# A change to a kernel

A Trainium2 kernel in Tile. Each change is traced through the code before it is run; then its result is given, and at the end why.

## The inputs

The reference program's inputs, by name, type and shape:

~~~text
L0_attn_x: float32 [2, 512, 512]
L0_attn_Wq: float32 [4096, 512]
L0_attn_Wk: float32 [1024, 512]
L0_attn_Wv: float32 [1024, 512]
L0_attn_Wo: float32 [512, 4096]
L0_attn_q_norm_w: float32 [128]
L0_attn_k_norm_w: float32 [128]
L0_ffn_gate_w: int32 [1376, 512]
L0_ffn_gate_s: float32 [1376]
L0_ffn_up_w: int32 [1376, 512]
L0_ffn_up_s: float32 [1376]
L0_ffn_down_w: int32 [512, 1376]
L0_ffn_down_s: float32 [512]
~~~

## The kernel

This version passes the check below.

~~~python
import math
from contextlib import ExitStack
import concourse.bass as bass
import concourse.tile as tile
from concourse import mybir
from concourse.bass import ts
from concourse.masks import make_identity
from concourse._compat import with_exitstack
F32 = mybir.dt.float32
I32 = mybir.dt.int32
AF = mybir.ActivationFunctionType
ALU = mybir.AluOpType
AX = mybir.AxisListType
P = 128
B, S, DM = 2, 512, 512
H, HKV, HD = 32, 8, 128
G = H // HKV
DFF = 1376
T = B * S
NT = T // P
NTB = S // P
NK = DM // P
NF = -(-DFF // P)
RMS_EPS = 1e-6
LN_EPS = 1e-5
NEG_INF = -1e30
MAX_INIT = 3e38
_START = 2 ** (-(2 ** (-(math.log2(H) - 3))))
SLOPES = [_START * _START**i for i in range(H)]
OFF = [i * (i + 1) // 2 * P for i in range(NTB)]
W = [(i + 1) * P for i in range(NTB)]
NS = OFF[-1] + W[-1]
PT_BANKS = [[0], [1, 3], [2]]
PT_OFF = {0: 0, 1: 512, 3: 896, 2: 1024}
@with_exitstack
def post_ln_block(
    ctx: ExitStack,
    tc: tile.TileContext,
    x: bass.AP,
    xt: bass.AP,
    wqt: bass.AP,
    wkt: bass.AP,
    wvt: bass.AP,
    wot: bass.AP,
    qnw: bass.AP,
    knw: bass.AP,
    gwt: bass.AP,
    gs: bass.AP,
    uwt: bass.AP,
    us: bass.AP,
    dwt: bass.AP,
    ds: bass.AP,
    out: bass.AP,
):
    nc = tc.nc
    PSUM = bass.MemoryType.PSUM
    const = ctx.enter_context(tc.tile_pool(name="const", bufs=1))
    small = ctx.enter_context(tc.tile_pool(name="small", bufs=4))
    wst = ctx.enter_context(tc.tile_pool(name="wst", bufs=2))
    ps_mm = ctx.enter_context(tc.tile_pool(name="ps_mm", bufs=2, space=PSUM))
    ps_s = ctx.enter_context(tc.tile_pool(name="ps_s", bufs=2, space=PSUM))
    ps_t = ctx.enter_context(tc.tile_pool(name="ps_t", bufs=2, space=PSUM))
    ps_o = ctx.enter_context(tc.tile_pool(name="ps_o", bufs=2, space=PSUM))
    xT = const.tile([P, NK, T], F32, tag="xT", name="xT")
    y = const.tile([P, NT, DM], F32, tag="y", name="y")
    ident = const.tile([P, P], F32, tag="ident", name="ident")
    make_identity(nc, ident)
    nhalf = const.tile([P, G + 1], F32, tag="nhalf", name="nhalf")
    nc.gpsimd.memset(nhalf, -0.5)
    rel = const.tile([P, S], F32, tag="rel", name="rel")
    nc.gpsimd.iota(
        rel,
        pattern=[[1, S]],
        base=-(S - P),
        channel_multiplier=-1,
        allow_small_or_imprecise_dtypes=True,
    )
    nc.gpsimd.affine_select(
        out=rel,
        in_=rel,
        compare_op=ALU.is_ge,
        fill=NEG_INF,
        base=S - P,
        pattern=[[-1, S]],
        channel_multiplier=1,
    )
    def rsqrt(dst, src, n):
        nc.gpsimd.tensor_tensor(dst, src, nhalf[:, :n], ALU.pow)
    def ffn_weights(fc):
        f0, fw = fc * P, min(P, DFF - fc * P)
        got = []
        for name, src in (("g", gwt), ("u", uwt)):
            wi = wst.tile([P, NK, P], I32, tag=f"w{name}i", name=f"w{name}i_{fc}")
            nc.sync.dma_start(
                wi[:, :, :fw], src[:, f0 : f0 + fw].rearrange("(kc p) f -> p kc f", p=P)
            )
            wf = wst.tile([P, NK, P], F32, tag=f"w{name}f", name=f"w{name}f_{fc}")
            nc.gpsimd.tensor_copy(wf[:, :, :fw], wi[:, :, :fw])
            got.append(wf)
        return got
    def layernorm(dst, src, name):
        stats = small.tile([P, 6], F32, tag="stats", name=f"stats_{name}")
        nc.vector.bn_stats(stats, src)
        mv = small.tile([P, 2], F32, tag="mv", name=f"mv_{name}")
        nc.vector.bn_aggr(mv, stats)
        ve = small.tile([P, 1], F32, tag="ve", name=f"ve_{name}")
        nc.vector.tensor_scalar_add(ve, mv[:, 1:2], LN_EPS)
        rstd = small.tile([P, 1], F32, tag="rstd", name=f"rstd_{name}")
        rsqrt(rstd, ve, 1)
        nc.vector.tensor_scalar(dst, src, mv[:, 0:1], rstd, ALU.subtract, ALU.mult)
    x1T = None
    def norm1(t):
        layernorm(y[:, t, :], y[:, t, :], f"a{t}")
        pt = ps_t.tile([P, NK, P], F32, tag="pt", name=f"ptx_{t}")
        for kc in range(NK):
            nc.tensor.transpose(pt[:, kc, :], y[:, t, ts(kc, P)], ident)
        nc.vector.tensor_copy(x1T[:, :, ts(t, P)], pt)
    with ExitStack() as att:
        wpool = att.enter_context(tc.tile_pool(name="wpool", bufs=2))
        qkv = att.enter_context(tc.tile_pool(name="qkv", bufs=3))
        soft = att.enter_context(tc.tile_pool(name="soft", bufs=3))
        tmp = att.enter_context(tc.tile_pool(name="tmp", bufs=2))
        def load_qkv(g):
            wq = wpool.tile([P, NK, G * HD], F32, tag="wq", name=f"wq_{g}")
            wkv = wpool.tile([P, NK, 2 * HD], F32, tag="wkv", name=f"wkv_{g}")
            nc.sync.dma_start(
                wq, wqt[:, ts(g, G * HD)].rearrange("(kc p) c -> p kc c", p=P)
            )
            for j, src in enumerate((wkt, wvt)):
                nc.sync.dma_start(
                    wkv[:, :, ts(j, HD)],
                    src[:, ts(g, HD)].rearrange("(kc p) c -> p kc c", p=P),
                )
            return wq, wkv
        def load_o(g):
            wo = wpool.tile([P, G, DM], F32, tag="wo", name=f"wo_{g}")
            nc.sync.dma_start(
                wo, wot[ts(g, G * HD), :].rearrange("(h p) c -> p h c", p=P)
            )
            return wo
        for kc in range(NK):
            nc.sync.dma_start(xT[:, kc, :], xt[ts(kc, P), :])
        w_qkv = {0: load_qkv(0)}
        qw = const.tile([P, 1], F32, tag="qw", name="qw")
        kw = const.tile([P, 1], F32, tag="kw", name="kw")
        nc.sync.dma_start(qw, qnw)
        nc.sync.dma_start(kw, knw)
        nc.vector.tensor_scalar_mul(qw, qw, 1.0 / math.sqrt(HD))
        gs_sb = const.tile([P, NF], F32, tag="gs", name="gs_sb")
        us_sb = const.tile([P, NF], F32, tag="us", name="us_sb")
        ds_sb = const.tile([P, DM], F32, tag="ds", name="ds_sb")
        w_o = {}
        tiles = {}
        def project(g, t):
            b, i = divmod(t, NTB)
            if i == 0:
                tiles[g, b] = (
                    qkv.tile([P, G, S], F32, tag="qT", name=f"qT_{g}_{b}"),
                    qkv.tile([P, S], F32, tag="kT", name=f"kT_{g}_{b}"),
                    qkv.tile([P, NTB, HD], F32, tag="v", name=f"v_{g}_{b}"),
                    qkv.tile([P, G, S], F32, tag="aT", name=f"aT_{g}_{b}"),
                )
            qT, kT, v, _ = tiles[g, b]
            wq, wkv = w_qkv[g]
            pq = ps_mm.tile([P, G, HD], F32, tag="mm", name=f"pq_{g}_{t}")
            pkv = ps_mm.tile([P, 2, HD], F32, tag="mm", name=f"pkv_{g}_{t}")
            for ps, w in ((pq, wq), (pkv, wkv)):
                for kc in range(NK):
                    nc.tensor.matmul(
                        ps.rearrange("p h d -> p (h d)"),
                        lhsT=xT[:, kc, ts(t, P)],
                        rhs=w[:, kc, :],
                        start=(kc == 0),
                        stop=(kc == NK - 1),
                    )
            sq = tmp.tile([P, G + 1, HD], F32, tag="sq", name=f"sq_{g}_{t}")
            nc.scalar.activation(sq[:, :G, :], pq, AF.Square)
            nc.scalar.activation(sq[:, G, :], pkv[:, 0, :], AF.Square)
            ms = small.tile([P, G + 1], F32, tag="ms", name=f"ms_{g}_{t}")
            nc.vector.tensor_reduce(ms, sq, AX.X, ALU.add)
            nc.vector.tensor_scalar(ms, ms, 1.0 / HD, RMS_EPS, ALU.mult, ALU.add)
            inv = small.tile([P, G + 1], F32, tag="inv", name=f"inv_{g}_{t}")
            rsqrt(inv, ms, G + 1)
            n = tmp.tile([P, G + 1, HD], F32, tag="n", name=f"n_{g}_{t}")
            nc.vector.tensor_tensor(
                n[:, :G, :], pq, inv[:, :G].unsqueeze(2).to_broadcast([P, G, HD]), ALU.mult
            )
            nc.vector.tensor_scalar_mul(n[:, G, :], pkv[:, 0, :], inv[:, G : G + 1])
            nc.scalar.copy(v[:, i, :], pkv[:, 1, :])
            ptq = ps_t.tile([P, G, P], F32, tag="pt", name=f"ptq_{g}_{t}")
            for h in range(G):
                nc.tensor.transpose(ptq[:, h, :], n[:, h, :], ident)
            nc.scalar.activation(qT[:, :, ts(i, P)], ptq, AF.Copy, scale=qw)
            ptk = ps_t.tile([P, P], F32, tag="pt", name=f"ptk_{g}_{t}")
            nc.tensor.transpose(ptk, n[:, G, :], ident)
            nc.vector.tensor_scalar_mul(kT[:, ts(i, P)], ptk, kw)
        bias = {}
        def attend1(g, b, h):
            qT, kT, _, _ = tiles[g, b]
            if b == 0:
                bh = soft.tile([P, S], F32, tag="bias", name=f"bias_{g}_{h}", bufs=5)
                nc.gpsimd.tensor_scalar(
                    bh, rel, SLOPES[g * G + h], 1.0, ALU.mult, ALU.mult
                )
                bias[h] = bh
            pr = soft.tile([P, NS], F32, tag="pr", name=f"pr_{g}_{b}_{h}")
            nmax = small.tile([P, NTB], F32, tag="nmax", name=f"nmax_{g}_{b}_{h}")
            den = small.tile([P, NTB], F32, tag="den", name=f"den_{g}_{b}_{h}")
            for i in range(NTB):
                sc = ps_s.tile([P, S], F32, tag="sc", name=f"sc_{g}_{b}_{h}_{i}")
                nc.tensor.matmul(
                    sc[:, : W[i]],
                    lhsT=qT[:, h, ts(i, P)],
                    rhs=kT[:, : W[i]],
                    start=True,
                    stop=True,
                )
                row = pr[:, OFF[i] : OFF[i] + W[i]]
                nc.vector.tensor_tensor_reduce(
                    out=row,
                    in0=sc[:, : W[i]],
                    in1=bias[h][:, S - W[i] :],
                    scale=-1.0,
                    scalar=MAX_INIT,
                    op0=ALU.add,
                    op1=ALU.min,
                    accum_out=nmax[:, i : i + 1],
                )
                nc.scalar.activation(
                    row,
                    row,
                    AF.Exp,
                    bias=nmax[:, i : i + 1],
                    scale=-1.0,
                    accum_out=den[:, i : i + 1],
                )
            rden = small.tile([P, NTB], F32, tag="rden", name=f"rden_{g}_{b}_{h}")
            nc.vector.reciprocal(rden, den)
            for i in range(NTB):
                row = pr[:, OFF[i] : OFF[i] + W[i]]
                nc.vector.tensor_scalar_mul(row, row, rden[:, i : i + 1])
            return g, b, h, pr
        def attend2(g, b, h, pr):
            _, _, v, aT = tiles[g, b]
            prT = soft.tile([P, NS], F32, tag="prT", name=f"prT_{g}_{b}_{h}")
            for n, keys in enumerate(PT_BANKS):
                base = PT_OFF[keys[0]]
                pt = ps_t.tile([P, S], F32, tag="pt", name=f"pt_{g}_{b}_{h}_{n}")
                width = 0
                for j in keys:
                    for i in range(j, NTB):
                        nc.tensor.transpose(
                            pt[:, width : width + P],
                            pr[:, OFF[i] + j * P : OFF[i] + (j + 1) * P],
                            ident,
                        )
                        width += P
                if n == 1:
                    nc.vector.tensor_copy(prT[:, base : base + width], pt[:, :width])
                else:
                    nc.scalar.copy(prT[:, base : base + width], pt[:, :width])
            po = ps_o.tile([P, S], F32, tag="po", name=f"pa_{g}_{b}_{h}")
            for j in range(NTB):
                nc.tensor.matmul(
                    po[:, j * P :],
                    lhsT=v[:, j, :],
                    rhs=prT[:, PT_OFF[j] : PT_OFF[j] + S - j * P],
                    start=(j == 0),
                    stop=(j == NTB - 1),
                )
            nc.scalar.copy(aT[:, h, :], po)
        def project_out(g, t):
            b, i = divmod(t, NTB)
            aT = tiles[g, b][3]
            po = ps_o.tile([P, DM], F32, tag="po", name=f"po_{g}_{t}")
            for h in range(G):
                nc.tensor.matmul(
                    po,
                    lhsT=aT[:, h, ts(i, P)],
                    rhs=w_o[g][:, h, :],
                    start=(h == 0),
                    stop=(h == G - 1),
                )
            nc.vector.tensor_tensor(y[:, t, :], y[:, t, :], po, ALU.add)
        for t in range(NT):
            project(0, t)
        nc.sync.dma_start(y, x.rearrange("(t p) c -> p t c", p=P))
        nc.sync.dma_start(gs_sb, gs)
        nc.sync.dma_start(us_sb, us)
        nc.sync.dma_start(ds_sb, ds.to_broadcast([P, DM]))
        pending = None
        for g in range(HKV):
            last = g == HKV - 1
            w_o[g] = load_o(g)
            if not last:
                w_qkv[g + 1] = load_qkv(g + 1)
            else:
                x1T = const.tile([P, NK, T], F32, tag="xT", name="x1T")
                ffn_w = {0: ffn_weights(0), 1: ffn_weights(1)}
            for step in range(NT):
                b, h = divmod(step, G)
                now = attend1(g, b, h)
                if pending is not None:
                    attend2(*pending)
                pending = now
                if g > 0:
                    project_out(g - 1, step)
                if not last:
                    project(g + 1, step)
                elif step >= NTB:
                    project_out(g, step - NTB)
                    norm1(step - NTB)
        attend2(*pending)
        for t in range(NTB, NT):
            project_out(HKV - 1, t)
            norm1(t)
    ffn = ctx.enter_context(tc.tile_pool(name="ffn", bufs=1))
    act = ctx.enter_context(tc.tile_pool(name="act", bufs=3))
    hT = ffn.tile([P, NF, T], F32, tag="hT", name="hT")
    wd = ffn.tile([P, NF, DM], F32, tag="wd", name="wd")
    def down_weights(fc):
        fw = min(P, DFF - fc * P)
        wi = wst.tile([P, DM], I32, tag="wdi", name=f"wdi_{fc}")
        nc.sync.dma_start(wi[:fw, :], dwt[fc * P : fc * P + fw, :])
        nc.gpsimd.tensor_copy(wd[:fw, fc, :], wi[:fw, :])
    for fc in range(NF):
        fw = min(P, DFF - fc * P)
        wg, wu = ffn_w.pop(fc)
        for b in range(B):
            pg = ps_mm.tile([P, S], F32, tag="mm", name=f"pg_{fc}_{b}")
            pu = ps_s.tile([P, S], F32, tag="sc", name=f"pu_{fc}_{b}")
            for ps, w in ((pg, wg), (pu, wu)):
                for kc in range(NK):
                    nc.tensor.matmul(
                        ps[:fw, :],
                        lhsT=w[:, kc, :fw],
                        rhs=x1T[:, kc, ts(b, S)],
                        start=(kc == 0),
                        stop=(kc == NK - 1),
                    )
            sg = act.tile([P, S], F32, tag="sg", name=f"sg_{fc}_{b}")
            gcol, ucol = gs_sb[:fw, fc : fc + 1], us_sb[:fw, fc : fc + 1]
            nc.scalar.activation(sg[:fw, :], pg[:fw, :], AF.Sigmoid, scale=gcol)
            nc.vector.scalar_tensor_tensor(
                sg[:fw, :], pg[:fw, :], gcol, sg[:fw, :], ALU.mult, ALU.mult
            )
            nc.vector.scalar_tensor_tensor(
                hT[:fw, fc, ts(b, S)], pu[:fw, :], ucol, sg[:fw, :], ALU.mult, ALU.mult
            )
        if fc + 2 < NF:
            ffn_w[fc + 2] = ffn_weights(fc + 2)
        down_weights(fc)
    for t in range(NT):
        po = ps_o.tile([P, DM], F32, tag="po", name=f"pd_{t}")
        for fc in range(NF):
            fw = min(P, DFF - fc * P)
            nc.tensor.matmul(
                po,
                lhsT=hT[:fw, fc, ts(t, P)],
                rhs=wd[:fw, fc, :],
                start=(fc == 0),
                stop=(fc == NF - 1),
            )
        z = act.tile([P, DM], F32, tag="z", name=f"z_{t}")
        nc.vector.tensor_tensor(z, po, ds_sb, ALU.mult)
        nc.gpsimd.tensor_add(z, z, y[:, t, :])
        o = act.tile([P, DM], F32, tag="o", name=f"o_{t}")
        layernorm(o, z, f"b{t}")
        nc.sync.dma_start(out[ts(t, P), :], o)
def kernel(**inputs):
    import numpy as np
    import concourse.bacc as bacc
    from concourse.bass_utils import run_bass_kernel_spmd
    a = {k: np.asarray(v) for k, v in inputs.items()}
    x = a["L0_attn_x"].reshape(T, DM)
    def columns(v):
        padded = np.zeros(NF * P, v.dtype)
        padded[:DFF] = v
        return padded.reshape(NF, P).T
    laid_out = {
        "x": x,
        "xt": x.T,
        "wqt": a["L0_attn_Wq"].T,
        "wkt": a["L0_attn_Wk"].T,
        "wvt": a["L0_attn_Wv"].T,
        "wot": a["L0_attn_Wo"].T,
        "qnw": a["L0_attn_q_norm_w"].reshape(HD, 1),
        "knw": a["L0_attn_k_norm_w"].reshape(HD, 1),
        "gwt": a["L0_ffn_gate_w"].T,
        "gs": columns(a["L0_ffn_gate_s"]),
        "uwt": a["L0_ffn_up_w"].T,
        "us": columns(a["L0_ffn_up_s"]),
        "dwt": a["L0_ffn_down_w"].T,
        "ds": a["L0_ffn_down_s"].reshape(1, DM),
    }
    nc = bacc.Bacc("TRN2", target_bir_lowering=False, num_devices=1)
    arrays, args = {}, []
    for name, v in laid_out.items():
        v = np.ascontiguousarray(v)
        arrays[f"in_{name}_dram"] = v
        args.append(
            nc.dram_tensor(
                f"in_{name}_dram", v.shape, mybir.dt.from_np(v.dtype), kind="ExternalInput"
            ).ap()
        )
    args.append(nc.dram_tensor("out_dram", (T, DM), F32, kind="ExternalOutput").ap())
    with tile.TileContext(nc) as tc:
        post_ln_block(tc, *args)
    r = run_bass_kernel_spmd(nc, [arrays], core_ids=[0])
    return r.results[0]["out_dram"].reshape(B, S, DM)
~~~

## The check

Each version is built for the chip and then run in the instruction-level simulator with its race detector on. The run must end, and the outputs must be finite and agree with the reference within bounds. A version can fail by a data race, a semaphore race, a deadlock, NaN or inf, wrong values, a read of memory that it has not written, or a refusal by the build. The simulator fills memory that was never written with NaN and refuses most reads of bytes that still belong to an earlier tile. Tile gives a tile its slot at its first write; tiles of one tag take their slots in the order in which the code first writes them, while other ready work may be reordered; a deadlock over slots is found when the kernel is built.

## Change 1, to the kernel above

~~~diff
--- before.py
+++ after.py
@@ -11,6 +11,7 @@
 AF = mybir.ActivationFunctionType
 ALU = mybir.AluOpType
 AX = mybir.AxisListType
+ENG = mybir.EngineType
 P = 128
 B, S, DM = 2, 512, 512
 H, HKV, HD = 32, 8, 128
@@ -21,17 +22,32 @@
 NTB = S // P
 NK = DM // P
 NF = -(-DFF // P)
+Q = 32
+NQ = P // Q
 RMS_EPS = 1e-6
 LN_EPS = 1e-5
 NEG_INF = -1e30
 MAX_INIT = 3e38
+LEAD = 3
 _START = 2 ** (-(2 ** (-(math.log2(H) - 3))))
 SLOPES = [_START * _START**i for i in range(H)]
-OFF = [i * (i + 1) // 2 * P for i in range(NTB)]
-W = [(i + 1) * P for i in range(NTB)]
-NS = OFF[-1] + W[-1]
-PT_BANKS = [[0], [1, 3], [2]]
-PT_OFF = {0: 0, 1: 512, 3: 896, 2: 1024}
+MM = 512 * 4 / 2.4e3
+TR = 0.107
+def merge(main, fill):
+    total_m = sum(c for c, _ in main) or 1.0
+    total_f = sum(c for c, _ in fill) or 1.0
+    i = j = 0
+    dm = df = 0.0
+    while i < len(main) or j < len(fill):
+        if j >= len(fill) or (i < len(main) and dm / total_m <= df / total_f):
+            c, f = main[i]
+            i += 1
+            dm += c
+        else:
+            c, f = fill[j]
+            j += 1
+            df += c
+        f()
 @with_exitstack
 def post_ln_block(
     ctx: ExitStack,
@@ -54,50 +70,30 @@
 ):
     nc = tc.nc
     PSUM = bass.MemoryType.PSUM
+    ctx.enter_context(
+        tc.manual_schedule(engines={ENG.PE, ENG.DVE, ENG.Activation, ENG.Pool, ENG.SP})
+    )
     const = ctx.enter_context(tc.tile_pool(name="const", bufs=1))
     small = ctx.enter_context(tc.tile_pool(name="small", bufs=4))
     wst = ctx.enter_context(tc.tile_pool(name="wst", bufs=2))
+    act = ctx.enter_context(tc.tile_pool(name="act", bufs=2))
     ps_mm = ctx.enter_context(tc.tile_pool(name="ps_mm", bufs=2, space=PSUM))
     ps_s = ctx.enter_context(tc.tile_pool(name="ps_s", bufs=2, space=PSUM))
     ps_t = ctx.enter_context(tc.tile_pool(name="ps_t", bufs=2, space=PSUM))
     ps_o = ctx.enter_context(tc.tile_pool(name="ps_o", bufs=2, space=PSUM))
-    xT = const.tile([P, NK, T], F32, tag="xT", name="xT")
     y = const.tile([P, NT, DM], F32, tag="y", name="y")
+    xts = ctx.enter_context(tc.tile_pool(name="xts", bufs=B))
+    xT = [xts.tile([P, NK, S], F32, tag="xT", name=f"xT_{b}") for b in range(B)]
+    x1T = {}
+    hT = {0: const.tile([P, NF, S], F32, tag="hT", name="hT_0")}
+    gs_sb = const.tile([P, NF], F32, tag="gs", name="gs_sb")
+    us_sb = const.tile([P, NF], F32, tag="us", name="us_sb")
+    ds_sb = const.tile([P, DM], F32, tag="ds", name="ds_sb")
     ident = const.tile([P, P], F32, tag="ident", name="ident")
-    make_identity(nc, ident)
     nhalf = const.tile([P, G + 1], F32, tag="nhalf", name="nhalf")
-    nc.gpsimd.memset(nhalf, -0.5)
     rel = const.tile([P, S], F32, tag="rel", name="rel")
-    nc.gpsimd.iota(
-        rel,
-        pattern=[[1, S]],
-        base=-(S - P),
-        channel_multiplier=-1,
-        allow_small_or_imprecise_dtypes=True,
-    )
-    nc.gpsimd.affine_select(
-        out=rel,
-        in_=rel,
-        compare_op=ALU.is_ge,
-        fill=NEG_INF,
-        base=S - P,
-        pattern=[[-1, S]],
-        channel_multiplier=1,
-    )
     def rsqrt(dst, src, n):
         nc.gpsimd.tensor_tensor(dst, src, nhalf[:, :n], ALU.pow)
-    def ffn_weights(fc):
-        f0, fw = fc * P, min(P, DFF - fc * P)
-        got = []
-        for name, src in (("g", gwt), ("u", uwt)):
-            wi = wst.tile([P, NK, P], I32, tag=f"w{name}i", name=f"w{name}i_{fc}")
-            nc.sync.dma_start(
-                wi[:, :, :fw], src[:, f0 : f0 + fw].rearrange("(kc p) f -> p kc f", p=P)
-            )
-            wf = wst.tile([P, NK, P], F32, tag=f"w{name}f", name=f"w{name}f_{fc}")
-            nc.gpsimd.tensor_copy(wf[:, :, :fw], wi[:, :, :fw])
-            got.append(wf)
-        return got
     def layernorm(dst, src, name):
         stats = small.tile([P, 6], F32, tag="stats", name=f"stats_{name}")
         nc.vector.bn_stats(stats, src)
@@ -108,263 +104,434 @@
         rstd = small.tile([P, 1], F32, tag="rstd", name=f"rstd_{name}")
         rsqrt(rstd, ve, 1)
         nc.vector.tensor_scalar(dst, src, mv[:, 0:1], rstd, ALU.subtract, ALU.mult)
-    x1T = None
+    def ffn_up(fc, b):
+        f0, fw = fc * P, min(P, DFF - fc * P)
+        got = {}
+        pieces = []
+        def load():
+            for name, src in (("g", gwt), ("u", uwt)):
+                wi = wst.tile([P, NK, P], I32, tag=f"w{name}i", name=f"w{name}i_{fc}_{b}")
+                nc.sync.dma_start(
+                    wi[:, :, :fw], src[:, f0 : f0 + fw].rearrange("(kc p) f -> p kc f", p=P)
+                )
+                wf = wst.tile([P, NK, P], F32, tag=f"w{name}f", name=f"w{name}f_{fc}_{b}")
+                nc.gpsimd.tensor_copy(wf[:, :, :fw], wi[:, :, :fw])
+                got[name] = wf
+        def mm(name, kc):
+            if kc == 0:
+                got["p" + name] = ps_mm.tile([P, S], F32, tag="mm", name=f"p{name}_{fc}_{b}")
+            nc.tensor.matmul(
+                got["p" + name][:fw, :],
+                lhsT=got[name][:, kc, :fw],
+                rhs=x1T[b][:, kc, :],
+                start=(kc == 0),
+                stop=(kc == NK - 1),
+            )
+            if kc < NK - 1:
+                return
+            if name == "g":
+                pg = got["pg"]
+                gcol = gs_sb[:fw, fc : fc + 1]
+                sg = act.tile([P, S], F32, tag="sg", name=f"sg_{fc}_{b}")
+                got["sg"] = sg
+                nc.scalar.activation(sg[:fw, :], pg[:fw, :], AF.Sigmoid, scale=gcol)
+                nc.vector.scalar_tensor_tensor(
+                    sg[:fw, :], pg[:fw, :], gcol, sg[:fw, :], ALU.mult, ALU.mult
+                )
+            else:
+                ucol = us_sb[:fw, fc : fc + 1]
+                nc.vector.scalar_tensor_tensor(
+                    hT[b][:fw, fc, :],
+                    got["pu"][:fw, :],
+                    ucol,
+                    got["sg"][:fw, :],
+                    ALU.mult,
+                    ALU.mult,
+                )
+        for name in ("g", "u"):
+            for kc in range(NK):
+                pieces.append((MM, lambda name=name, kc=kc: mm(name, kc)))
+        return load, pieces
     def norm1(t):
         layernorm(y[:, t, :], y[:, t, :], f"a{t}")
+    def x1_transpose(t):
         pt = ps_t.tile([P, NK, P], F32, tag="pt", name=f"ptx_{t}")
         for kc in range(NK):
             nc.tensor.transpose(pt[:, kc, :], y[:, t, ts(kc, P)], ident)
-        nc.vector.tensor_copy(x1T[:, :, ts(t, P)], pt)
+        b, i = divmod(t, NTB)
+        if i == 0:
+            x1T[b] = xts.tile([P, NK, S], F32, tag="xT", name=f"x1T_{b}")
+        nc.vector.tensor_copy(x1T[b][:, :, ts(i, P)], pt)
+    ups = [(fc, b) for b in range(B) for fc in range(NF)]
+    loaded = {}
+    def load_up(n):
+        if n < len(ups):
+            load, pieces = ffn_up(*ups[n])
+            load()
+            loaded[n] = pieces
+    next_up = 0
+    queue = []
+    def up_pieces(budget):
+        nonlocal next_up, queue
+        got, spent = [], 0.0
+        while spent < budget:
+            if not queue:
+                queue = loaded.pop(next_up)
+                n = next_up
+                next_up += 1
+                c0, f0 = queue[0]
+                def first(f0=f0, n=n):
+                    load_up(n + 2)
+                    f0()
+                queue[0] = (c0, first)
+            got.append(queue.pop(0))
+            spent += got[-1][0]
+        return got
     with ExitStack() as att:
+        xp = att.enter_context(tc.tile_pool(name="xp", bufs=1))
         wpool = att.enter_context(tc.tile_pool(name="wpool", bufs=2))
-        qkv = att.enter_context(tc.tile_pool(name="qkv", bufs=3))
-        soft = att.enter_context(tc.tile_pool(name="soft", bufs=3))
+        kvp = att.enter_context(tc.tile_pool(name="kvp", bufs=4))
+        qp = att.enter_context(tc.tile_pool(name="qp", bufs=LEAD + 2))
+        soft = att.enter_context(tc.tile_pool(name="soft", bufs=2))
         tmp = att.enter_context(tc.tile_pool(name="tmp", bufs=2))
-        def load_qkv(g):
+        qw = xp.tile([P, 1], F32, tag="qw", name="qw")
+        kw = xp.tile([P, 1], F32, tag="kw", name="kw")
+        w_q, w_kv, w_o, bias = {}, {}, {}, {}
+        def load_q(g, split):
             wq = wpool.tile([P, NK, G * HD], F32, tag="wq", name=f"wq_{g}")
+            w_q[g] = wq
+            src = wqt[:, ts(g, G * HD)].rearrange("(kc p) c -> p kc c", p=P)
+            if split:
+                for kc in range(NK):
+                    nc.sync.dma_start(wq[:, kc, :], src[:, kc, :])
+                    nc.sync.dma_start(xT[0][:, kc, :], xt[ts(kc, P), :S])
+            else:
+                nc.sync.dma_start(wq, src)
+        def load_kv(g):
             wkv = wpool.tile([P, NK, 2 * HD], F32, tag="wkv", name=f"wkv_{g}")
-            nc.sync.dma_start(
-                wq, wqt[:, ts(g, G * HD)].rearrange("(kc p) c -> p kc c", p=P)
-            )
+            w_kv[g] = wkv
             for j, src in enumerate((wkt, wvt)):
                 nc.sync.dma_start(
                     wkv[:, :, ts(j, HD)],
                     src[:, ts(g, HD)].rearrange("(kc p) c -> p kc c", p=P),
                 )
-            return wq, wkv
         def load_o(g):
             wo = wpool.tile([P, G, DM], F32, tag="wo", name=f"wo_{g}")
-            nc.sync.dma_start(
-                wo, wot[ts(g, G * HD), :].rearrange("(h p) c -> p h c", p=P)
-            )
-            return wo
-        for kc in range(NK):
-            nc.sync.dma_start(xT[:, kc, :], xt[ts(kc, P), :])
-        w_qkv = {0: load_qkv(0)}
-        qw = const.tile([P, 1], F32, tag="qw", name="qw")
-        kw = const.tile([P, 1], F32, tag="kw", name="kw")
+            w_o[g] = wo
+            nc.sync.dma_start(wo, wot[ts(g, G * HD), :].rearrange("(h p) c -> p h c", p=P))
+        units = [(g, b, i) for g in range(HKV - 2) for b in range(B) for i in range(NTB)]
+        units += [(g, b, i) for b in range(B) for g in (HKV - 2, HKV - 1) for i in range(NTB)]
+        NU = len(units)
+        load_q(0, True)
+        load_kv(0)
         nc.sync.dma_start(qw, qnw)
         nc.sync.dma_start(kw, knw)
+        for kc in range(NK):
+            nc.sync.dma_start(xT[1][:, kc, :], xt[ts(kc, P), S:])
+        load_o(0)
+        nc.sync.dma_start(y, x.rearrange("(t p) c -> p t c", p=P))
+        load_q(1, False)
+        load_kv(1)
+        load_o(1)
+        nc.sync.dma_start(gs_sb, gs)
+        nc.sync.dma_start(us_sb, us)
+        nc.sync.dma_start(ds_sb, ds.to_broadcast([P, DM]))
+        make_identity(nc, ident)
+        nc.gpsimd.memset(nhalf, -0.5)
+        for h in range(G):
+            nc.gpsimd.iota(
+                rel[ts(h, Q), :],
+                pattern=[[1, S]],
+                base=-(S - Q),
+                channel_multiplier=-1,
+                allow_small_or_imprecise_dtypes=True,
+            )
+            nc.gpsimd.affine_select(
+                out=rel[ts(h, Q), :],
+                in_=rel[ts(h, Q), :],
+                compare_op=ALU.is_ge,
+                fill=NEG_INF,
+                base=S - Q,
+                pattern=[[-1, S]],
+                channel_multiplier=1,
+            )
+        pr_of = []
+        for i in range(NTB):
+            pr = xp.tile([P, NQ, (i + 1) * P], F32, tag=f"pr{i}", name=f"pr{i}")
+            nc.vector.memset(pr, 0.0)
+            pr_of.append(pr)
         nc.vector.tensor_scalar_mul(qw, qw, 1.0 / math.sqrt(HD))
-        gs_sb = const.tile([P, NF], F32, tag="gs", name="gs_sb")
-        us_sb = const.tile([P, NF], F32, tag="us", name="us_sb")
-        ds_sb = const.tile([P, DM], F32, tag="ds", name="ds_sb")
-        w_o = {}
-        tiles = {}
-        def project(g, t):
-            b, i = divmod(t, NTB)
-            if i == 0:
-                tiles[g, b] = (
-                    qkv.tile([P, G, S], F32, tag="qT", name=f"qT_{g}_{b}"),
-                    qkv.tile([P, S], F32, tag="kT", name=f"kT_{g}_{b}"),
-                    qkv.tile([P, NTB, HD], F32, tag="v", name=f"v_{g}_{b}"),
-                    qkv.tile([P, G, S], F32, tag="aT", name=f"aT_{g}_{b}"),
-                )
-            qT, kT, v, _ = tiles[g, b]
-            wq, wkv = w_qkv[g]
-            pq = ps_mm.tile([P, G, HD], F32, tag="mm", name=f"pq_{g}_{t}")
-            pkv = ps_mm.tile([P, 2, HD], F32, tag="mm", name=f"pkv_{g}_{t}")
-            for ps, w in ((pq, wq), (pkv, wkv)):
-                for kc in range(NK):
-                    nc.tensor.matmul(
-                        ps.rearrange("p h d -> p (h d)"),
-                        lhsT=xT[:, kc, ts(t, P)],
-                        rhs=w[:, kc, :],
-                        start=(kc == 0),
-                        stop=(kc == NK - 1),
+        def make_bias(g):
+            bg = soft.tile([P, S], F32, tag="bias", name=f"bias_{g}")
+            for h in range(G):
+                nc.gpsimd.tensor_scalar(
+                    bg[ts(h, Q), :], rel[ts(h, Q), :], SLOPES[g * G + h], 1.0, ALU.mult, ALU.mult
+                )
+            bias[g] = bg
+        make_bias(0)
+        tiles, qTs, ns, prs, prTs, pos, aTs = {}, {}, {}, {}, {}, {}, {}
+        def project(u, home=(ps_mm, "mm")):
+            g, b, i = u
+            t = b * NTB + i
+            key = f"{g}_{t}"
+            ps = {}
+            def mm(name, kc):
+                w = w_q[g] if name == "pq" else w_kv[g]
+                if kc == 0:
+                    ps[name] = home[0].tile([P, w.shape[2]], F32, tag=home[1], name=f"{name}_{key}")
+                nc.tensor.matmul(
+                    ps[name],
+                    lhsT=xT[b][:, kc, ts(i, P)],
+                    rhs=w[:, kc, :],
+                    start=(kc == 0),
+                    stop=(kc == NK - 1),
+                )
+                if kc < NK - 1:
+                    return
+                if name == "pq":
+                    ps["sq"] = tmp.tile([P, G + 1, HD], F32, tag="sq", name=f"sq_{key}")
+                    nc.scalar.activation(
+                        ps["sq"][:, :G, :], ps["pq"].rearrange("p (h d) -> p h d", h=G), AF.Square
                     )
-            sq = tmp.tile([P, G + 1, HD], F32, tag="sq", name=f"sq_{g}_{t}")
-            nc.scalar.activation(sq[:, :G, :], pq, AF.Square)
-            nc.scalar.activation(sq[:, G, :], pkv[:, 0, :], AF.Square)
-            ms = small.tile([P, G + 1], F32, tag="ms", name=f"ms_{g}_{t}")
-            nc.vector.tensor_reduce(ms, sq, AX.X, ALU.add)
-            nc.vector.tensor_scalar(ms, ms, 1.0 / HD, RMS_EPS, ALU.mult, ALU.add)
-            inv = small.tile([P, G + 1], F32, tag="inv", name=f"inv_{g}_{t}")
-            rsqrt(inv, ms, G + 1)
-            n = tmp.tile([P, G + 1, HD], F32, tag="n", name=f"n_{g}_{t}")
+                else:
+                    finish()
+            def finish():
+                pq = ps["pq"].rearrange("p (h d) -> p h d", h=G)
+                pkv = ps["pkv"].rearrange("p (h d) -> p h d", h=2)
+                sq = ps["sq"]
+                if i == 0:
+                    tiles[g, b] = (
+                        kvp.tile([P, S], F32, tag="kT", name=f"kT_{g}_{b}"),
+                        kvp.tile([P, NTB, HD], F32, tag="v", name=f"v_{g}_{b}"),
+                    )
+                nc.scalar.activation(sq[:, G, :], pkv[:, 0, :], AF.Square)
+                nc.scalar.copy(tiles[g, b][1][:, i, :], pkv[:, 1, :])
+                ms = small.tile([P, G + 1], F32, tag="ms", name=f"ms_{key}")
+                nc.vector.tensor_reduce(ms, sq, AX.X, ALU.add)
+                nc.vector.tensor_scalar(ms, ms, 1.0 / HD, RMS_EPS, ALU.mult, ALU.add)
+                inv = small.tile([P, G + 1], F32, tag="inv", name=f"inv_{key}")
+                rsqrt(inv, ms, G + 1)
+                n = tmp.tile([P, G + 1, HD], F32, tag="n", name=f"n_{key}")
+                ps["inv"], ps["n"] = inv, n
+                ns[u] = ps
+            pieces = [(MM, lambda kc=kc: mm("pq", kc)) for kc in range(NK)]
+            pieces += [(MM / 2, lambda kc=kc: mm("pkv", kc)) for kc in range(NK)]
+            return pieces
+        def normalize_qk(u):
+            g, b, i = u
+            ps = ns[u]
+            pq = ps["pq"].rearrange("p (h d) -> p h d", h=G)
+            pkv = ps["pkv"].rearrange("p (h d) -> p h d", h=2)
+            n, inv = ps["n"], ps["inv"]
             nc.vector.tensor_tensor(
                 n[:, :G, :], pq, inv[:, :G].unsqueeze(2).to_broadcast([P, G, HD]), ALU.mult
             )
             nc.vector.tensor_scalar_mul(n[:, G, :], pkv[:, 0, :], inv[:, G : G + 1])
-            nc.scalar.copy(v[:, i, :], pkv[:, 1, :])
-            ptq = ps_t.tile([P, G, P], F32, tag="pt", name=f"ptq_{g}_{t}")
+        def transpose_qk(u):
+            g, b, i = u
+            n = ns.pop(u)["n"]
+            kT = tiles[g, b][0]
+            ptq = ps_t.tile([P, G, P], F32, tag="pt", name=f"ptq_{g}_{b}_{i}")
             for h in range(G):
                 nc.tensor.transpose(ptq[:, h, :], n[:, h, :], ident)
-            nc.scalar.activation(qT[:, :, ts(i, P)], ptq, AF.Copy, scale=qw)
-            ptk = ps_t.tile([P, P], F32, tag="pt", name=f"ptk_{g}_{t}")
+            qT = qp.tile([P, NQ, G, Q], F32, tag="qT", name=f"qT_{g}_{b}_{i}")
+            qTs[u] = qT
+            nc.scalar.activation(
+                qT,
+                ptq.rearrange("p h (a r) -> p a h r", a=NQ),
+                AF.Copy,
+                scale=qw,
+            )
+            ptk = ps_t.tile([P, P], F32, tag="pt", name=f"ptk_{g}_{b}_{i}")
             nc.tensor.transpose(ptk, n[:, G, :], ident)
             nc.vector.tensor_scalar_mul(kT[:, ts(i, P)], ptk, kw)
-        bias = {}
-        def attend1(g, b, h):
-            qT, kT, _, _ = tiles[g, b]
-            if b == 0:
-                bh = soft.tile([P, S], F32, tag="bias", name=f"bias_{g}_{h}", bufs=5)
-                nc.gpsimd.tensor_scalar(
-                    bh, rel, SLOPES[g * G + h], 1.0, ALU.mult, ALU.mult
-                )
-                bias[h] = bh
-            pr = soft.tile([P, NS], F32, tag="pr", name=f"pr_{g}_{b}_{h}")
-            nmax = small.tile([P, NTB], F32, tag="nmax", name=f"nmax_{g}_{b}_{h}")
-            den = small.tile([P, NTB], F32, tag="den", name=f"den_{g}_{b}_{h}")
-            for i in range(NTB):
-                sc = ps_s.tile([P, S], F32, tag="sc", name=f"sc_{g}_{b}_{h}_{i}")
+        def scores(u):
+            g, b, i = u
+            key = f"{g}_{b}_{i}"
+            got = {}
+            def tile_of(a):
+                w = i * P + (a + 1) * Q
+                if a == 0:
+                    got["nmax"] = small.tile([P, NQ], F32, tag="nmax", name=f"nmax_{key}")
+                    got["den"] = small.tile([P, NQ], F32, tag="den", name=f"den_{key}")
+                sc = ps_s.tile([P, S], F32, tag="sc", name=f"sc_{key}_{a}")
                 nc.tensor.matmul(
-                    sc[:, : W[i]],
-                    lhsT=qT[:, h, ts(i, P)],
-                    rhs=kT[:, : W[i]],
+                    sc[:, :w],
+                    lhsT=qTs[u][:, a, :, :],
+                    rhs=tiles[g, b][0][:, :w],
                     start=True,
                     stop=True,
                 )
-                row = pr[:, OFF[i] : OFF[i] + W[i]]
+                row = pr_of[i][:, a, :w]
                 nc.vector.tensor_tensor_reduce(
                     out=row,
-                    in0=sc[:, : W[i]],
-                    in1=bias[h][:, S - W[i] :],
+                    in0=sc[:, :w],
+                    in1=bias[g][:, S - w :],
                     scale=-1.0,
                     scalar=MAX_INIT,
                     op0=ALU.add,
                     op1=ALU.min,
-                    accum_out=nmax[:, i : i + 1],
+                    accum_out=got["nmax"][:, a : a + 1],
                 )
                 nc.scalar.activation(
                     row,
                     row,
                     AF.Exp,
-                    bias=nmax[:, i : i + 1],
+                    bias=got["nmax"][:, a : a + 1],
                     scale=-1.0,
-                    accum_out=den[:, i : i + 1],
-                )
-            rden = small.tile([P, NTB], F32, tag="rden", name=f"rden_{g}_{b}_{h}")
-            nc.vector.reciprocal(rden, den)
-            for i in range(NTB):
-                row = pr[:, OFF[i] : OFF[i] + W[i]]
-                nc.vector.tensor_scalar_mul(row, row, rden[:, i : i + 1])
-            return g, b, h, pr
-        def attend2(g, b, h, pr):
-            _, _, v, aT = tiles[g, b]
-            prT = soft.tile([P, NS], F32, tag="prT", name=f"prT_{g}_{b}_{h}")
-            for n, keys in enumerate(PT_BANKS):
-                base = PT_OFF[keys[0]]
-                pt = ps_t.tile([P, S], F32, tag="pt", name=f"pt_{g}_{b}_{h}_{n}")
-                width = 0
-                for j in keys:
-                    for i in range(j, NTB):
-                        nc.tensor.transpose(
-                            pt[:, width : width + P],
-                            pr[:, OFF[i] + j * P : OFF[i] + (j + 1) * P],
-                            ident,
+                    accum_out=got["den"][:, a : a + 1],
+                )
+                if a == NQ - 1:
+                    rden = small.tile([P, NQ], F32, tag="rden", name=f"rden_{key}")
+                    nc.vector.reciprocal(rden, got["den"])
+                    for c in range(NQ):
+                        wc = i * P + (c + 1) * Q
+                        rc = pr_of[i][:, c, :wc]
+                        nc.gpsimd.tensor_scalar(
+                            rc, rc, rden[:, c : c + 1], 1.0, ALU.mult, ALU.mult
                         )
-                        width += P
-                if n == 1:
-                    nc.vector.tensor_copy(prT[:, base : base + width], pt[:, :width])
+                    qTs.pop(u)
+            cost = [max(2 * TR, (i * P + (a + 1) * Q) / S * MM) for a in range(NQ)]
+            return [(cost[a], lambda a=a: tile_of(a)) for a in range(NQ)]
+        def transposes(u):
+            g, b, i = u
+            key = f"{g}_{b}_{i}"
+            def block(j):
+                prT = soft.tile([P, S], F32, tag="prT", name=f"prT_{key}_{j}", bufs=NTB + 1)
+                prTs[u, j] = prT
+                pt = ps_t.tile([P, S], F32, tag="pt", name=f"pt_{key}_{j}")
+                for a in range(NQ):
+                    nc.tensor.transpose(pt[:, ts(a, P)], pr_of[i][:, a, ts(j, P)], ident)
+                if j % 2 == 0:
+                    nc.scalar.copy(prT, pt)
                 else:
-                    nc.scalar.copy(prT[:, base : base + width], pt[:, :width])
-            po = ps_o.tile([P, S], F32, tag="po", name=f"pa_{g}_{b}_{h}")
-            for j in range(NTB):
+                    nc.vector.tensor_copy(prT, pt)
+            return [(4 * TR, lambda j=j: block(j)) for j in range(i + 1)]
+        def values(u):
+            g, b, i = u
+            def block(j):
+                if j == 0:
+                    pos[u] = ps_o.tile([P, S], F32, tag="po", name=f"pa_{g}_{b}_{i}")
                 nc.tensor.matmul(
-                    po[:, j * P :],
-                    lhsT=v[:, j, :],
-                    rhs=prT[:, PT_OFF[j] : PT_OFF[j] + S - j * P],
+                    pos[u],
+                    lhsT=tiles[g, b][1][:, j, :],
+                    rhs=prTs.pop((u, j)),
                     start=(j == 0),
-                    stop=(j == NTB - 1),
-                )
-            nc.scalar.copy(aT[:, h, :], po)
-        def project_out(g, t):
-            b, i = divmod(t, NTB)
-            aT = tiles[g, b][3]
-            po = ps_o.tile([P, DM], F32, tag="po", name=f"po_{g}_{t}")
-            for h in range(G):
+                    stop=(j == i),
+                )
+                if j == i:
+                    aT = soft.tile([P, G, P], F32, tag="aT", name=f"aT_{g}_{b}_{i}")
+                    aTs[u] = aT
+                    nc.scalar.copy(
+                        aT.rearrange("p h (a r) -> p a h r", a=NQ),
+                        pos.pop(u).rearrange("p (a h r) -> p a h r", a=NQ, h=G),
+                    )
+            return [(MM, lambda j=j: block(j)) for j in range(i + 1)]
+        def project_out(u):
+            g, b, i = u
+            t = b * NTB + i
+            got = {}
+            def mm(h):
+                if h == 0:
+                    got["po"] = ps_o.tile([P, DM], F32, tag="po", name=f"po_{g}_{t}")
                 nc.tensor.matmul(
-                    po,
-                    lhsT=aT[:, h, ts(i, P)],
+                    got["po"],
+                    lhsT=aTs[u][:, h, :],
                     rhs=w_o[g][:, h, :],
                     start=(h == 0),
                     stop=(h == G - 1),
                 )
-            nc.vector.tensor_tensor(y[:, t, :], y[:, t, :], po, ALU.add)
-        for t in range(NT):
-            project(0, t)
-        nc.sync.dma_start(y, x.rearrange("(t p) c -> p t c", p=P))
-        nc.sync.dma_start(gs_sb, gs)
-        nc.sync.dma_start(us_sb, us)
-        nc.sync.dma_start(ds_sb, ds.to_broadcast([P, DM]))
-        pending = None
-        for g in range(HKV):
-            last = g == HKV - 1
-            w_o[g] = load_o(g)
-            if not last:
-                w_qkv[g + 1] = load_qkv(g + 1)
-            else:
-                x1T = const.tile([P, NK, T], F32, tag="xT", name="x1T")
-                ffn_w = {0: ffn_weights(0), 1: ffn_weights(1)}
-            for step in range(NT):
-                b, h = divmod(step, G)
-                now = attend1(g, b, h)
-                if pending is not None:
-                    attend2(*pending)
-                pending = now
-                if g > 0:
-                    project_out(g - 1, step)
-                if not last:
-                    project(g + 1, step)
-                elif step >= NTB:
-                    project_out(g, step - NTB)
-                    norm1(step - NTB)
-        attend2(*pending)
-        for t in range(NTB, NT):
-            project_out(HKV - 1, t)
-            norm1(t)
+                if h == G - 1:
+                    nc.vector.tensor_tensor(y[:, t, :], y[:, t, :], got["po"], ALU.add)
+                    aTs.pop(u)
+            return [(MM, lambda h=h: mm(h)) for h in range(G)]
+        def run(pieces):
+            for _, f in pieces:
+                f()
+        def qk_pieces(u):
+            return [(0.0, lambda: normalize_qk(u)), (5 * TR, lambda: transpose_qk(u))]
+        homes = [(ps_mm, "mm"), (ps_s, "sc"), (ps_o, "po")]
+        for n in range(LEAD):
+            run(project(units[n], homes[n]))
+            if n > 0:
+                run(qk_pieces(units[n - 1]))
+        started = {}
+        for s in range(NU + 2):
+            main, fill = [], []
+            cur = units[s] if s < NU else None
+            prev = units[s - 1] if 0 < s <= NU else None
+            old = units[s - 2] if 1 < s else None
+            ahead = units[s + LEAD] if s + LEAD < NU else None
+            before = units[s + LEAD - 1] if s + LEAD - 1 < NU else None
+            if cur is not None:
+                g, b, i = cur
+                if b == 0 and i == 0 and g + 1 < HKV:
+                    make_bias(g + 1)
+            if ahead is not None and ahead[1] == 0 and ahead[2] == 0 and ahead[0] > 1:
+                load_q(ahead[0], False)
+                load_kv(ahead[0])
+            if old is not None and old[1] == 0 and old[2] == 0 and old[0] > 1:
+                load_o(old[0])
+            sc = scores(cur) if cur is not None else []
+            tr = transposes(prev) if prev is not None else []
+            va = values(prev) if prev is not None else []
+            while sc or tr:
+                if sc:
+                    main.append(sc.pop(0))
+                if tr:
+                    main.append(tr.pop(0))
+            main += va
+            if old is not None:
+                fill += project_out(old)
+            if before is not None:
+                fill += qk_pieces(before)
+            if ahead is not None:
+                fill += project(ahead)
+            if s >= 3:
+                done = units[s - 3]
+                if done[0] == HKV - 1:
+                    t = done[1] * NTB + done[2]
+                    norm1(t)
+                    fill += [(4 * TR, lambda t=t: x1_transpose(t))]
+            if s == NU - 6:
+                load_up(0)
+                load_up(1)
+            if ahead is None and s >= NU - 2:
+                fill += up_pieces(6.0)
+            merge(main, fill)
+        norm1(NT - 1)
     ffn = ctx.enter_context(tc.tile_pool(name="ffn", bufs=1))
-    act = ctx.enter_context(tc.tile_pool(name="act", bufs=3))
-    hT = ffn.tile([P, NF, T], F32, tag="hT", name="hT")
+    hT[1] = ffn.tile([P, NF, S], F32, tag="hT1", name="hT_1")
     wd = ffn.tile([P, NF, DM], F32, tag="wd", name="wd")
-    def down_weights(fc):
-        fw = min(P, DFF - fc * P)
-        wi = wst.tile([P, DM], I32, tag="wdi", name=f"wdi_{fc}")
-        nc.sync.dma_start(wi[:fw, :], dwt[fc * P : fc * P + fw, :])
-        nc.gpsimd.tensor_copy(wd[:fw, fc, :], wi[:fw, :])
-    for fc in range(NF):
-        fw = min(P, DFF - fc * P)
-        wg, wu = ffn_w.pop(fc)
-        for b in range(B):
-            pg = ps_mm.tile([P, S], F32, tag="mm", name=f"pg_{fc}_{b}")
-            pu = ps_s.tile([P, S], F32, tag="sc", name=f"pu_{fc}_{b}")
-            for ps, w in ((pg, wg), (pu, wu)):
-                for kc in range(NK):
-                    nc.tensor.matmul(
-                        ps[:fw, :],
-                        lhsT=w[:, kc, :fw],
-                        rhs=x1T[:, kc, ts(b, S)],
-                        start=(kc == 0),
-                        stop=(kc == NK - 1),
-                    )
-            sg = act.tile([P, S], F32, tag="sg", name=f"sg_{fc}_{b}")
-            gcol, ucol = gs_sb[:fw, fc : fc + 1], us_sb[:fw, fc : fc + 1]
-            nc.scalar.activation(sg[:fw, :], pg[:fw, :], AF.Sigmoid, scale=gcol)
-            nc.vector.scalar_tensor_tensor(
-                sg[:fw, :], pg[:fw, :], gcol, sg[:fw, :], ALU.mult, ALU.mult
-            )
-            nc.vector.scalar_tensor_tensor(
-                hT[:fw, fc, ts(b, S)], pu[:fw, :], ucol, sg[:fw, :], ALU.mult, ALU.mult
-            )
-        if fc + 2 < NF:
-            ffn_w[fc + 2] = ffn_weights(fc + 2)
-        down_weights(fc)
+    run(up_pieces(3.0))
+    x1_transpose(NT - 1)
+    down = 0
+    while next_up < len(ups):
+        run(up_pieces(2 * NK * MM))
+        if down < NF:
+            fc = down
+            down += 1
+            fw = min(P, DFF - fc * P)
+            wi = ffn.tile([P, DM], I32, tag="wdi", name=f"wdi_{fc}", bufs=2)
+            nc.sync.dma_start(wi[:fw, :], dwt[fc * P : fc * P + fw, :])
+            nc.gpsimd.tensor_copy(wd[:fw, fc, :], wi[:fw, :])
+    run(queue)
     for t in range(NT):
+        b, i = divmod(t, NTB)
         po = ps_o.tile([P, DM], F32, tag="po", name=f"pd_{t}")
         for fc in range(NF):
             fw = min(P, DFF - fc * P)
             nc.tensor.matmul(
                 po,
-                lhsT=hT[:fw, fc, ts(t, P)],
+                lhsT=hT[b][:fw, fc, ts(i, P)],
                 rhs=wd[:fw, fc, :],
                 start=(fc == 0),
                 stop=(fc == NF - 1),
             )
-        z = act.tile([P, DM], F32, tag="z", name=f"z_{t}")
+        z = ffn.tile([P, DM], F32, tag="z", name=f"z_{t}", bufs=2)
         nc.vector.tensor_tensor(z, po, ds_sb, ALU.mult)
         nc.gpsimd.tensor_add(z, z, y[:, t, :])
-        o = act.tile([P, DM], F32, tag="o", name=f"o_{t}")
+        o = ffn.tile([P, DM], F32, tag="o", name=f"o_{t}", bufs=2)
         layernorm(o, z, f"b{t}")
         nc.sync.dma_start(out[ts(t, P), :], o)
 def kernel(**inputs):
~~~

### Trace

1. Hunks in order.
 - Constants: `Q = 32`, `NQ = 4`, `LEAD = 3`, `MM`, `TR` and `merge` come in; `OFF`, `W` and the `PT_*` tables go.
 - Setup: `tc.manual_schedule` on five engines; `act` bufs 2; `xT` split per batch (`xts`, two slots); `hT` split in two.
 - `ffn_up`, `up_pieces` and `load_up` replace `ffn_weights`, with `wst` at two slots per tag.
 - Attention: score tiles hold four heads by 32 queries; `pr_of[i]` are four fixed tiles; normalization moves to Pool; projections run three units ahead, using banks of `ps_mm`, `ps_s` and `ps_o` at the start.
 - Tail: `wd` is loaded inside the loop over the remaining up units.

2. Query layout. `qT` is [P, a, h, r], so `lhsT=qTs[u][:, a, :, :]` has 4·32 = 128 columns and score partition 32h+r. The bias slice `bias[g][:, S - w :]` with w = 128i+32(a+1) puts key k at column 512−w+k. There `rel` is k−w+32−r = k−(128i+32a+r), which is key minus query. `affine_select` keeps 480+r−c ≥ 0, the same as k ≤ q. This counts r from each slice's first partition; the Trainium skill does not say how the iota counts channels, and no printed line suggests otherwise. `make_bias` scales each 32-partition slice with its head's slope.

3. Could transposes read unwritten or stale columns of `pr_of`? For i=0, a=0 only 32 of 128 columns are written. `nc.vector.memset(pr, 0.0)` covers the whole tile first, and later users of the same i always write the same w. Columns past w stay zero, which is the right masked probability. Scaling on Pool touches `:wc` only, in SBUF, with a [P,1] scalar and an immediate.

4. Value path. `pt[:, ts(a, P)]` gives columns a,h,r. `pos` is [HD, a h r], and the ACT copy rearranges it into `aT` [HD, h, a r]. `project_out` reads `aT[:, h, :]` as 128 queries in order. All views have at most three free dimensions. Values agree with the reference arithmetic.

5. Units: NU = 48+16 = 64. The last sixteen are (6,0), (7,0), (6,1), (7,1), four each. Before the loop, units 0, 1, 2 are projected into mm, sc, po, and units 0 and 1 are normalized and transposed. At s=0 unit 2 is transposed before unit 3 is projected. Generally unit u is projected at u−3, transposed at u−2, scored at u, its values taken at u+1 and its output projected at u+2. Each read follows its write.

6. PSUM: four pools of two banks make eight.
 - mm: `normalize_qk` of the previous unit stands before `project(ahead)` in `fill`, so both slots are free.
 - po: unit 2's two tiles die at s=0, where `values` is empty. Later, one `pos` and one `po` live together, exactly two.
 - sc and pt are evacuated by the piece that fills them.
 - The last projection is at s=60 and its normalization at s=61; up units take mm from s=62.

7. SBUF slots.
 - `prT`: at most four live of five.
 - `aT`: the old one and the new one, two of two; the one before died in the prior step.
 - `qT`: about three of five. `v` lives about eight steps against four-step blocks: three of four at most.
 - `bias`: bias 7 is made at unit 48, after bias 5's last read at unit 47. Biases 6 and 7 remain.
 - `wq_7` arrives at s=49; `wq_5` was last used at s=44. `wo_7` arrives at s=54; `wo_5` ended at s=49.
 - x1T_0 is first written at s=55; xT_0 was last read projecting unit 55 at s=52. x1T_1 is written at s=63; xT_1 ended at s=60.

8. Space. Outer pools come to about 81.7 KB and attention pools to about 116.8 KB, 198.5 KB in all. The SBUF page of the Trainium skill gives about 208 KiB usable, 212992 bytes, so the margin is about 14 KB. The tail pool (57 KB) replaces the attention pools.

9. Up counts. MM is 0.8533. A budget of 6.0 takes eight pieces, because seven sum to 5.97. Steps 62 to 65 therefore take units 0 to 3 whole. `up_pieces(3.0)` takes the four gate pieces of unit 4. The loop has 140 pieces left. At eight per pass (or nine, if rounding falls short) it runs at least 15 passes, so all 11 `wd` chunks load. Neither case pops index 22. `run(queue)` finishes the last pieces.

10. Is x1T complete? Units 52–55 are transposed at s=55–58 and batch-0 up work starts at s=62. Units 60–62 are transposed at s=63–65; t=7 after the four gate pieces of unit 4. Batch 1 begins at up unit 11. `project_out` of each unit runs one step before its `norm1`.

11. The suspicious order: `first` calls `load_up(n + 2)` before `f0()`. With two slots, the Pool copy into `wgf_{n+2}` needs the slot of `wgf_n`, whose matmuls are written later. Can the engines deadlock?
 - n=0, s=62: Pool waits for up 0's matmuls. Until those finish, PE needs only probabilities scaled at s=61, ahead of this copy on Pool, plus weights already copied. DVE and ACT work there needs no later Pool result. PE finishes up 0 and Pool resumes.
 - n=1, s=63: `norm1(4)` has its Pool `rsqrt` before the merge, so `x1_transpose(4)` does not wait behind the copy. Probabilities of unit 62, scaled behind the n=0 copies, wait only on up 0, earlier on PE.
 - n=3, s=65: `norm1(7)`'s Pool op follows copies waiting on up 3, which PE has already issued.
 - n=4: `wuf_6` waits on up 4's second half, written after `x1_transpose(7)`. That transpose needs `norm1(7)`, whose `rsqrt` precedes the n=4 copies on Pool. No cycle.

12. Loop middle, n=12: Pool waits for the up matmuls of n=12 in the next pass; `wd` copies queue behind them. PE reads `wd` only after all ups. SP issues wgi, wui, wdi in the order in which Pool consumes them. Thus an early-written slot request blocks Pool for a time but closes no circle. A slot goes out at first write, and other engines' queues advance independently.

13. Remaining operands: DMA of int32 weights, PSUM reads on ACT and DVE only, Pool operands all SBUF. `gs_sb`, `us_sb`, `ds_sb`, `ident` and `nhalf` are written before use. For chunk 10, fw=96 on both `hT` and `wd`.

14. Weighing: no certain fault was found. The riskiest new access is the `wgf_{n+2}` write requested before `wgf_n` is read; it is closed by `norm1(NT - 1)` standing before `run(up_pieces(3.0))` and by PE needing no later Pool result. A lesser risk is a builder that allots slots in global program order, and the channel base of the sliced iota. The forecast is a pass.

Verdict before the run: it passes the check (chance of passing: 82 in 100).

### Result

The version passed the check. It also gave the right result on a Trainium2 chip.

## Why change 1 passed

A near version deadlocked:

~~~text
DeadlockException: Deadlock detected!
Tile pq_0_1_202 (needed by I-203, InstMatmult from kernel.py::282) is waiting for a slot of tag 'mm' of pool 'ps_mm' (bufs=2); all of that tag's slots are held by pkv_0_0_187, pq_0_0_180.
Tile wq_2_1352 (needed by I-1353, InstDMACopy from kernel.py::209) is waiting for a slot of tag 'wq' of pool 'wpool' (bufs=2); all of that tag's slots are held by wq_0_114, wq_1_135.
If the tiles on a line above must be live at the same time, raise bufs= for their tag or give some of them another tag.
  line 573, in kernel: with tile.TileContext(nc) as tc:
~~~

From that version to this one:

~~~diff
--- before.py
+++ after.py
@@ -271,5 +271,5 @@
         make_bias(0)
         tiles, qTs, ns, prs, prTs, pos, aTs = {}, {}, {}, {}, {}, {}, {}
-        def project(u):
+        def project(u, home=(ps_mm, "mm")):
             g, b, i = u
             t = b * NTB + i
@@ -279,5 +279,5 @@
                 w = w_q[g] if name == "pq" else w_kv[g]
                 if kc == 0:
-                    ps[name] = ps_mm.tile([P, w.shape[2]], F32, tag="mm", name=f"{name}_{key}")
+                    ps[name] = home[0].tile([P, w.shape[2]], F32, tag=home[1], name=f"{name}_{key}")
                 nc.tensor.matmul(
                     ps[name],
@@ -451,6 +451,7 @@
         def qk_pieces(u):
             return [(0.0, lambda: normalize_qk(u)), (5 * TR, lambda: transpose_qk(u))]
+        homes = [(ps_mm, "mm"), (ps_s, "sc"), (ps_o, "po")]
         for n in range(LEAD):
-            run(project(units[n]))
+            run(project(units[n], homes[n]))
             if n > 0:
                 run(qk_pieces(units[n - 1]))
~~~

The fragile place is the prologue. `run(project(units[n], homes[n]))` comes before `run(qk_pieces(units[n - 1]))`, so unit n's PSUM tiles are first written while the previous pair is still unread by `normalize_qk`.

The near version put every pair in `ps_mm`, bufs=2. Its message names `pq_0_1_202` waiting with `pq_0_0_180` and `pkv_0_0_187` holding both slots. Their last reader, unit 0's `normalize_qk`, is on the vector engine behind unit 1's `tensor_reduce`. That needs unit 1's squares, hence `pq_0_1`. `manual_schedule` is likely what keeps this order. The `wq_2` line is likely a consequence: `wq_0` is still needed by the blocked projections.

`homes` gives units 0, 1 and 2 the mm, sc and po slots, two each. Unit 1 is normalized at n=2, before the first scores take sc. Unit 2 is normalized at s=0, before anything else takes po. In the loop `fill += qk_pieces(before)` precedes `fill += project(ahead)`, so mm suffices. The old kernel normalized inside `project`, before the next unit.

The rule, from the message and code: the last reader of a slot must not be queued behind work that needs the tile waiting for that slot. Standing ahead in the code is not enough to deadlock: `load_up(n + 2)` stands ahead of the last readers of `wgf_n`, and this version passes.

The trace in hindsight. The forecast was right. Steps 5 and 6 decided it: they place units 0 to 2 in mm, sc and po and put `normalize_qk` before `project(ahead)` in the loop. They never ask what one shared tag would do in the prologue, and step 14 ranks the `wgf_{n+2}` request as riskiest instead.

One sentence of step 6 is false for the prologue: "sc and pt are evacuated by the piece that fills them". `pq_0_1` and `pkv_0_1` sit in sc until `qk_pieces(units[1])` at n=2.

The recounted space sums, up-piece counts and weight slots hold. Step 2 left the iota's channel base open and step 14 the builder's slot order. The pass settles both for the simulator and build, and the chip's right result covers the iota there.

To carry over. When a change runs work several units ahead under a manual schedule, count the PSUM slots in the prologue separately from the loop, and check that the last reader of each slot is not queued behind work needing the tile waiting for that slot.
